# A change to a kernel

A Trainium2 kernel in raw Bass. Each change is traced through the code before it is run; then its result is given, and at the end why.

## The inputs

From the reference program:

~~~python
kernel_name = 'mk_gnn_preln_d4_gnn_r8_7a2d5b'
~~~

The reference program's inputs, by name, type and shape:

~~~text
x: float32 [6250, 160]
src: int32 [206250]
dst: int32 [206250]
edge_attr_12: float32 [206250, 12]
edge_attr_16: float32 [206250, 16]
edge_attr_4: float32 [206250, 4]
node_vec1: float32 [6250, 1]
L0_gnn_W_sc0: float32 [64, 64]
L0_gnn_W_sc1: float32 [32, 32]
L0_gnn_W_l1_0: float32 [64, 64]
L0_gnn_W_l1_1: float32 [32, 32]
L0_gnn_W_fc1: float32 [12, 100]
L0_gnn_W_fc2: float32 [100, 192]
L0_gnn_W_l2_0: float32 [96, 64]
L0_gnn_W_l2_1: float32 [96, 32]
L1_gnn_gamma_s: float32 [64]
L1_gnn_beta_s: float32 [64]
L1_gnn_gamma_v: float32 [32]
L1_gnn_Ws_src: float32 [64, 64]
L1_gnn_Wv_src: float32 [32, 32]
L1_gnn_Ws_dst: float32 [64, 64]
L1_gnn_Wv_dst: float32 [32, 32]
L1_gnn_W_rbf: float32 [16, 224]
L1_gnn_W_alpha: float32 [96, 64]
L1_gnn_alpha_dot: float32 [1, 4, 16]
L1_gnn_Ws_val: float32 [96, 64]
L1_gnn_Wv_val: float32 [128, 32]
L1_gnn_Wg: float32 [64, 32]
L1_gnn_w2_ss: float32 [64]
L1_gnn_w2_sv: float32 [64]
L1_gnn_w2_vs: float32 [32]
L1_gnn_w2_vv0: float32 [32]
L1_gnn_w2_vv1: float32 [32]
L1_gnn_Ws_vlin: float32 [96, 64]
L1_gnn_Wv_vlin: float32 [128, 32]
L1_gnn_Wps: float32 [64, 64]
L1_gnn_Wpv: float32 [32, 32]
L2_gnn_W1: float32 [64, 64]
L2_gnn_W2: float32 [32, 64]
L2_gnn_W3: float32 [64, 32]
L2_gnn_W4: float32 [32, 32]
L2_gnn_W5: float32 [32, 32]
L2_gnn_Ws: float32 [64, 64]
L2_gnn_Wv: float32 [32, 32]
L3_gnn_Wm_ss: float32 [64, 64]
L3_gnn_Wm_vv: float32 [32, 64]
L3_gnn_Wm_sv: float32 [64, 32]
L3_gnn_Wm_vs: float32 [32, 32]
L3_gnn_Lm_s: float32 [64, 64]
L3_gnn_Lm_v: float32 [32, 32]
L3_gnn_Wu_ss: float32 [64, 64, 64]
L3_gnn_Wu_vv: float32 [32, 32, 64]
L3_gnn_Wu_sv: float32 [64, 32, 32]
L3_gnn_Wu_vs: float32 [32, 64, 32]
L3_gnn_Lu_s: float32 [64, 64]
L3_gnn_Lu_v: float32 [32, 32]
~~~

## The kernel

This version passes the check below. Parts that the changes do not touch are left out, as marked.

~~~python
from contextlib import ExitStack, contextmanager
import concourse.bass as bass
from concourse import mybir
from concourse.alu_op_type import AluOpType as ALU
FP = mybir.dt.float32
BF = mybir.dt.bfloat16
I32 = mybir.dt.int32
ACT = mybir.ActivationFunctionType
AX = mybir.AxisListType.X
P = 128
G = 4
S, V = 64, 32
D = S + 3 * V
DX = D + 2 * V
NB = 7
# ... lines 16 to 21 stand in the diff
    return S + V * (c % 3)
def spread(ap, axis, n):
    ap = ap.unsqueeze(axis)
    shape = list(ap.shape)
    shape[axis] = n
    return ap.broadcast_to(shape)
def after(eng, sem, value):
    if isinstance(value, int) and value <= 0:
        return
    eng.wait_ge(sem, value)
# ... lines 32 to 37 left out
        mine.append(nc.alloc_semaphore(name=f"{tag}_{name}"))
# ... lines 39 to 42 left out
def weight_phase(nc, e):
    w = e.ins
    T, NT = e.T, e.NT
    loads, scales = [], []
# ... lines 47 to 91 left out
    for row, ws, wv in ((0, "L3_gnn_Lm_s", "L3_gnn_Lm_v"), (D, "L3_gnn_Wm_ss", "L3_gnn_Wm_vs")):
# ... lines 93 to 117 left out
    loads.append((e.wfc1[96:108, :], w["L0_gnn_W_fc1"]))
    loads.append((e.wfc2[:, :], w["L0_gnn_W_fc2"]))
    scales.append((e.wfc2[:, 0:2 * S + V], 100.0 ** -0.5))
# ... lines 121 to 135 stand in the diff
    loads.append((e.wsval[:, :], w["L1_gnn_Ws_val"]))
    loads.append((e.wvval[:, :], w["L1_gnn_Wv_val"]))
    for c in range(3):
# ... lines 139 to 161 left out
    with ExitStack() as ctx:
        hsel = ctx.enter_context(nc.sbuf_tensor("head_of_row", [P, H], FP))
        cleared = ctx.enter_context(nc.semaphore("weights_cleared"))
        loaded = ctx.enter_context(nc.semaphore("weights_loaded"))
        masks = ctx.enter_context(nc.semaphore("masks_made"))
        scaled = ctx.enter_context(nc.semaphore("weights_scaled"))
        block = ctx.enter_context(nc.Block())
# ... lines 169 to 176 left out
        def _(pool):
# ... lines 178 to 182 left out
            nc.gpsimd.affine_select(out=hsel[:, :], in_=hsel[:, :], compare_op=ALU.is_ge, fill=0.0,
                                    base=0, pattern=[[-V, H]], channel_multiplier=1).then_inc(masks, 1)
            pool.wait_ge(masks, 2)
            nc.gpsimd.affine_select(out=hsel[:, :], in_=hsel[:, :], compare_op=ALU.is_ge, fill=0.0,
                                    base=V - 1, pattern=[[V, H]], channel_multiplier=-1).then_inc(masks, 1)
        @block.vector
        def _(dve):
# ... lines 190 to 204 left out
            nc.vector.tensor_scalar(e.vl[:, 0:S], e.vl[:, 0:S], e.w2v[:, 0:1], 0.5 * C3, ALU.mult, ALU.mult)
            nc.vector.tensor_scalar(e.vl[:, S:S + V], e.vl[:, S:S + V], e.w2v[:, 1:2], 0.5, ALU.mult, ALU.mult)
            nc.vector.tensor_scalar(e.vl[:, S + V:], e.vl[:, S + V:], e.w2v[:, 2:3], 0.5 * 2.0 ** -0.5,
                                    ALU.mult, ALU.mult).then_inc(scaled, 1)
# ... lines 209 to 219 stand in the diff
FT = S + LOCAL + 1
def bucket_phase(nc, e):
    T, NBK, M = e.T, e.NT, e.M
    chunks = [(a, min(T, a + 404)) for a in range(0, T, 404)]
    wide = chunks[0][1]
    PIECE, BUFS = min(T, 64), 3
    pieces = [(a, min(T, a + PIECE)) for a in range(0, T, PIECE)]
    rows = M * G
    fill = min(rows, 32)
    fills = -(-rows // fill)
    with ExitStack() as ctx:
        def sb(name, shape, dt=FP):
            return ctx.enter_context(nc.sbuf_tensor(f"bucket_{name}", shape, dt))
        def ps(name):
            return ctx.enter_context(nc.psum_tensor(f"bucket_{name}", [P, 512], FP))
        sem = ctx.enter_context(semaphores(nc, "bucket"))
        rec = sb("records", [P, BUFS, PIECE, REC])
# ... lines 237 to 239 left out
        junk = sb("junk", [P, 2, T])
        counts, before, first = sb("counts", [P, NBK]), sb("before", [P, NBK]), sb("first", [P, NBK])
# ... lines 242 to 249 left out
        part_i, part_f = sb("part_i", [P, 1], I32), sb("part_f", [P, 1])
        row_i = sb("row_i", [P, P], I32)
        total, earlier, slots, first_of = ps("total"), ps("earlier"), ps("slots"), ps("first_of")
        ones_made, masks, dummy_made = sem("ones_made"), sem("masks"), sem("dummy_made")
        filled, filled2 = sem("filled"), sem("filled2")
        rec_loaded = [sem(f"loaded{b}") for b in range(BUFS)]
# ... lines 256 to 261 left out
        block = ctx.enter_context(nc.Block())
# ... lines 263 to 328 left out
        def _(dve):
            n_chain = [0]
            def chained(ins):
                n_chain[0] += 1
                ins.then_inc(chain, 1)
                dve.wait_ge(chain, n_chain[0])
            def set_local(k):
# ... lines 336 to 341 stand in the diff
                chained(nc.vector.tensor_copy(block_of[:, :], number[:, :]))
                for b in range(NBK):
                    after(dve, counted, NBK * r + b - 1)
                    nc.vector.scalar_tensor_tensor(
                        out=junk[:, b % 2, :], in0=block_of[:, :], scalar=float(b), in1=ones[:, :],
                        op0=ALU.is_equal, op1=ALU.mult, accum_out=counts[:, b:b + 1]).then_inc(counted, 1)
# ... lines 348 to 366 left out
            def place_chunk(r, c, done):
# ... lines 368 to 377 left out
                def put_there(k):
# ... lines 379 to 381 left out
                    nc.vector.tensor_copy(first[:, k:k + 1], run[:, k % 3, w - 1:w]).then_inc(put, 1)
# ... lines 383 to 398 left out
            nc.vector.memset(dummy[:, :, LOCAL:LOCAL + 1], -1.0).then_inc(dummy_made, 1)
# ... lines 400 to 402 left out
                set_local(k)
            dve.wait_ge(masks, 1)
# ... lines 405 to 411 stand in the diff
            for k in range(min(BUFS, len(pieces)), len(pieces)):
                set_local(k)
# ... lines 414 to 419 left out
            for k, (a, z) in enumerate(pieces):
                after(dve, rec2_stored[k % 2], 16 * (k // 2))
                to = rec2[:, k % 2, 0:z - a, :]
# ... lines 423 to 426 left out
                nc.vector.tensor_copy(to[:, :, REC2].bitcast(I32), place[:, a:z]).then_inc(rec2_made, 1)
def compose_phase(nc, e):
    with ExitStack() as ctx:
# ... lines 430 to 432 left out
        first = ctx.enter_context(nc.sbuf_tensor("compose_wT_a", [P, 4 * D], FP))
        rest = ctx.enter_context(nc.sbuf_tensor("compose_wT_b", [V, 4 * D], FP))
        turned = [ctx.enter_context(nc.psum_tensor(f"compose_T{k}", [P, 512], FP)) for k in range(4)]
# ... lines 436 to 438 left out
        block = ctx.enter_context(nc.Block())
# ... lines 440 to 467 left out
def linear_phase(nc, e, macros):
    W, HALF = 4 * D, 2 * D
    with ExitStack() as ctx:
        def sb(name, shape, dt=FP):
            return ctx.enter_context(nc.sbuf_tensor(f"lin_{name}", shape, dt))
        sem = ctx.enter_context(semaphores(nc, "lin"))
        rec, rows_g = sb("records", [P, U, G, REC]), sb("gathered", [P, U, G, D])
        eq, terms = sb("same_node", [P, 2, G, P]), sb("terms", [P, 2, G, 4, D])
        acc = sb("sums", [P, U, 2, HALF])
        total = [ctx.enter_context(nc.psum_tensor(f"lin_total{k}", [P, 2, 512], FP)) for k in range(2)]
        rec_loaded, gathered, stored = ([sem(f"{n}{b}") for b in range(U)]
                                        for n in ("rec_loaded", "gathered", "stored"))
        vec_made, act_made, summed, folded = sem("vec_made"), sem("act_made"), sem("summed"), sem("folded")
        acc_cleared, pool_passed = sem("acc_cleared"), sem("pool_passed")
        block = ctx.enter_context(nc.Block())
# ... lines 483 to 536 left out
        def _(act):
            def prepare(b, i):
# ... lines 539 to 541 left out
                for g in range(G):
                    for k in range(2, 4):
                        last = nc.scalar.activation(terms[:, b % 2, g, k, :], rows_g[:, b, g, :], ACT.Copy,
                                                    scale=rec[:, b, g, ATTR + k:ATTR + k + 1])
# ... lines 546 to 548 left out
        def _(pe):
            def sums(b, i):
# ... lines 551 to 565 left out
        def sb(name, shape, dt=FP):
            return ctx.enter_context(nc.sbuf_tensor(f"mes_{name}", shape, dt))
        sem = ctx.enter_context(semaphores(nc, "mes"))
        rec, terms = sb("records", [P, U, G, REC2]), sb("terms", [P, U, G, W])
        eq, along = sb("same_node", [P, 2, G, P]), sb("along", [P, G, 3, V])
        acc = sb("sums", [P, U, 2, HALF])
        total = [ctx.enter_context(nc.psum_tensor(f"mes_total{k}", [P, 2, 512], FP)) for k in range(2)]
        rec_loaded, gathered, stored = ([sem(f"{n}{b}") for b in range(U)]
                                        for n in ("rec_loaded", "gathered", "stored"))
        vec_made, act_made, summed, folded = sem("vec_made"), sem("act_made"), sem("summed"), sem("folded")
        acc_cleared, pool_passed, dot_chain = sem("acc_cleared"), sem("pool_passed"), sem("dot_chain")
        block = ctx.enter_context(nc.Block())
# ... lines 578 to 662 left out
        def sb(name, shape, dt=FP):
            return ctx.enter_context(nc.sbuf_tensor(f"mew_{name}", shape, dt))
        sem = ctx.enter_context(semaphores(nc, "mew"))
        rows_g, turned, out = sb("gathered", [P, BUFS, W]), sb("turned", [P, 2, 5 * P]), sb("out", [P, BUFS, D])
        T = [ctx.enter_context(nc.psum_tensor(f"mew_T{k}", [P, 1024], FP)) for k in range(2)]
        O = [ctx.enter_context(nc.psum_tensor(f"mew_o{k}", [P, 512], FP)) for k in range(2)]
        gathered, stored = ([sem(f"{n}{b}") for b in range(BUFS)] for n in ("gathered", "stored"))
        T_made, T_copied, O_made, O_copied = sem("T_made"), sem("T_copied"), sem("O_made"), sem("O_copied")
        block = ctx.enter_context(nc.Block())
# ... lines 672 to 720 left out
    loads, scales = [], []
# ... lines 722 to 731 left out
        block = ctx.enter_context(nc.Block())
# ... lines 733 to 749 left out
        def sb(name, shape, dt=FP):
            return ctx.enter_context(nc.sbuf_tensor(f"{tag}_{name}", shape, dt))
# ... lines 752 to 759 left out
        acc = [sb(f"acc{k}", [P, NB, in_w]) for k in range(in_n)]
# ... lines 761 to 790 left out
        block = ctx.enter_context(nc.Block())
# ... lines 792 to 849 left out
            def chained(j, ins):
                n_chain[0] += 1
                ins.then_inc(chain, 1)
                after(dve, chain, per_step * j + n_chain[0])
# ... lines 854 to 1047 left out
            def products(j, src, chunk_list, ready, T, E, M, O, mult):
                transpose(j, 0, src, chunk_list, ready, T, E)
                for t in range(NB):
                    if t + 1 < NB:
                        transpose(j, t + 1, src, chunk_list, ready, T, E)
                    after(pe, E, NB * j + t + 1)
                    after(pe, O, NB * j + t - 1 if t else NB * j)
                    mult(t).then_inc(M, 1)
# ... lines 1056 to 1148 left out
U = 4
def pipeline(eng, macros, *stages, depth=U):
    def slot(m, i=None):
        for ahead, f in stages:
            if i is not None:
                f((m + ahead) % depth, i + (m + ahead) // depth)
            elif 0 <= m + ahead < macros:
                f((m + ahead) % depth, (m + ahead) // depth)
    aheads = [ahead for ahead, _ in stages]
    for m in range(-max(aheads), depth):
        slot(m)
    with eng.Fori(1, macros // depth - 1) as i:
        for m in range(depth):
            slot(m, i)
    for m in range(macros - depth, macros - min(0, min(aheads))):
        slot(m)
def radial_phase(nc, e, macros):
    W = 2 * S + 2 * V
    AW = 384
    with ExitStack() as ctx:
        def sb(name, shape, dt=FP):
            return ctx.enter_context(nc.sbuf_tensor(f"rad_{name}", shape, dt))
# ... lines 1171 to 1174 left out
        feat, rec, turned = wide[:, :, :, 0:S], wide[:, :, :, S:], sb("turned", [P, 2, G * P])
        act_h, eq = sb("hidden", [100, 2, G * P]), sb("same_node", [P, 2, G, P])
        ws, wv2, wv3 = sb("weighted_s", [P, G, 2, S]), sb("weighted_v", [P, G, 3, V]), sb("dot_v", [P, G, 3, V])
        dots, mid = sb("dot_terms", [P, G, 3, V]), sb("messages", [P, 2, G, AW])
        acc = sb("sums", [P, U, AW])
        T, hid, pw = [ps(f"turned{b}") for b in range(2)], ps("hidden_linear"), ps("weights", 1024)
        total = [ps(f"total{b}") for b in range(2)]
        rec_loaded, gathered, stored = ([sem(f"{n}{b}") for b in range(U)]
# ... lines 1183 to 1187 left out
        acc_cleared, pool_passed, pe_passed = sem("acc_cleared"), sem("pool_passed"), sem("pe_passed")
        block = ctx.enter_context(nc.Block())
# ... lines 1190 to 1220 left out
        def _(dve):
# ... lines 1222 to 1226 left out
            def messages(b, i):
# ... lines 1228 to 1236 left out
                vec = src[:, :, S:D].rearrange("p g (c u) -> p g c u", c=3)
# ... lines 1238 to 1244 left out
                to = mid[:, b % 2, :, :]
# ... lines 1246 to 1279 left out
        def _(pe):
# ... lines 1281 to 1300 left out
            def sums(b, i):
# ... lines 1302 to 1308 left out
def attention_phase(nc, e, edge_macros, macros):
    NH = H * (HW + 1)
# ... lines 1311 to 1313 left out
    E1 = 2 * S + 8 * V
    with ExitStack() as ctx:
        def sb(name, shape, dt=FP):
            return ctx.enter_context(nc.sbuf_tensor(f"att_{name}", shape, dt))
        def ps(name, cols=512):
# ... lines 1319 to 1335 stand in the diff
        old, minus = sb("old_max", [P, H]), sb("minus_max", [P, 2, H])
        diff, fac, ex = sb("max_difference", [P, 2, H]), sb("factor", [P, 2, H]), sb("exps", [P, 2, G, H])
        z = sb("products", [P, G, 4, D])
        two, res = sb("half_sums", [P, G, 2, D]), sb("values", [P, G, D])
        pp, told, acc = sb("weighted_values", [P, G, NH]), sb("scaled_old", [P, NH]), sb("sums", [P, 2, NH])
        F = ps("front", 2048)
        B = [ps(f"back{k}") for k in range(4)]
        rec2_rest = sb("records2_rest", [P, max(rest, 1), REC2 + 1])
        rbf_loaded, row_loaded, gathered, stored = (
            [sem(f"{n}{b}") for b in range(2)] for n in ("rbf_loaded", "row_loaded", "gathered", "stored"))
# ... lines 1346 to 1358 stand in the diff
        def bank(k):
            return F[:, 512 * k:512 * k + 512]
        def heads(ap):
            return ap.rearrange("p (h w) -> p h w", h=H)
        @block.sync
        def _(sp):
            def load(b, i):
                after(sp, pp_done, U * i + (b - U + 1))
                sp.dma_start(rec[:, b, :, :], e.recs[bass.ds((U * i + b) * (G * P), G * P), :]
# ... lines 1368 to 1378 stand in the diff
            def load2(b, i):
                after(sp, rec2_sent[b], 16 * share[b] * i)
                sp.dma_start(rec2[:, b, 0:share[b], :].rearrange("p g r -> p (g r)"),
                             e.pre2[:, bass.ds((turn * i + sum(share[:b])) * (REC2 + 1), share[b] * (REC2 + 1))])\
# ... lines 1383 to 1390 left out
        def _(pool):
            def passed():
                pool.sem_inc(pool_passed, 1)
            def ends(b, i):
                m, c, q = U * i + b, b % 2, (U // 2) * i + b // 2
                pool.wait_ge(rec_loaded[b], 16 * (i + 1))
                after(pool, msg_done, m - 1)
                passed()
                for g in range(G):
                    for to, table, col in ((ga, e.tab_src, SRC), (gb, e.tab_dst, DST)):
                        pool.indirect_dma_start(
                            out=to[:, c, g, :], out_offset=None, in_=table[:, :],
                            in_offset=bass.IndirectOffsetOnAxis(ap=rec[:, b, g, col:col + 1].bitcast(I32), axis=0))\
                            .then_inc(gathered[c], 16)
            def send2(b, i):
                pool.wait_ge(rec2_loaded[b], 16 * (i + 1))
                passed()
                for g in range(share[b]):
                    pool.indirect_dma_start(
# ... lines 1410 to 1416 stand in the diff
                    pool.indirect_dma_start(
                        out=e.recs2[:, :], out_offset=bass.IndirectOffsetOnAxis(
# ... lines 1419 to 1423 left out
        @block.vector
        def _(dve):
# ... lines 1426 to 1479 stand in the diff
                nc.vector.tensor_tensor(dot[:], t1[:, :, 0], t1[:, :, 1], ALU.add).then_inc(f1_chain, 1)
                nc.vector.tensor_tensor(m1v[:, :, :, 0:S], spread(xs[:], 2, 3),
                                        spread(rec[:, b, :, ATTR + 1:ATTR + 4], 3, S), ALU.mult)
                dve.wait_ge(f1_chain, 3 * m + 3)
                nc.vector.tensor_tensor(m1v[:, :, :, S + V:], t2[:], t3[:], ALU.subtract)
# ... lines 1485 to 1512 stand in the diff
                    a = V * k
                    last = nc.vector.tensor_tensor(
# ... lines 1515 to 1554 stand in the diff
                    m, c, q = U * i + b, b % 2, (U // 2) * i + b // 2
# ... lines 1556 to 1570 stand in the diff
                for k in range(4):
                    act.wait_ge(T_done, 4 * m + k + 1)
                    after(act, vv_done if k else gate_done, m)
# ... lines 1574 to 1634 stand in the diff
            def values(b, i):
                m, c, q = U * i + b, b % 2, (U // 2) * i + b // 2
                pe.wait_ge(m1_done, m + 1)
                after(pe, tg_done, m)
                for k in range(4):
                    if k >= 2:
                        pe.wait_ge(evac, 4 * m + k - 1)
# ... lines 1642 to 1645 left out
                    last.then_inc(T_done, 1)
                pe.wait_ge(evac, 4 * m + 1)
                nc.tensor.matmul(bank(0), e.walval[:, :], m1t[0:S + V, 0, :], start=True, stop=True)\
                    .then_inc(al_done, 1)
                pe.wait_ge(evac, 4 * m + 3)
                nc.tensor.matmul(bank(2)[0:3 * V, :], e.wgc[:, :], m1t[0:S + V, 0, :], start=True, stop=True)\
                    .then_inc(gate_done, 1)
                pe.wait_ge(evac, 4 * m + 4)
                for k in range(3):
                    last = nc.tensor.matmul(bank(1)[V * k:V * k + V, :], e.wvval[:, :], m1t[:, 1 + k, :],
                                            start=True, stop=True)
                last.then_inc(vv_done, 1)
            def sums(b, i):
# ... lines 1659 to 1669 stand in the diff
    e.NT = ins["z_cols"].shape[1]
    e.T = ins["src_cols"].shape[1]
    e.NP = e.NT * P
    macros = e.T // G
# ... lines 1674 to 1684 left out
    e.ft = dram("features_ordered", [e.M * FT, G * P])
    with ExitStack() as ctx:
        def sb(name, shape, dt=FP):
            return ctx.enter_context(nc.sbuf_tensor(name, shape, dt))
# ... lines 1689 to 1693 left out
        with ExitStack() as edges:
            def sb(name, shape, dt=FP):
                return edges.enter_context(nc.sbuf_tensor(name, shape, dt))
            e.src, e.dst = (sb(n, [P, e.T], I32) for n in ("src", "dst"))
            e.y = sb("attr", [P, e.T, 4])
            e.w0, e.w1, e.w2 = pair("w0", 2 * D), pair("w1", 2 * DX), pair("w2", 4 * D)
# ... lines 1700 to 1713 stand in the diff
            weight_phase(nc, e)
            node_phase(nc, e, "n0", "x", "radial", ins["x_rows"], base[0], None, e.w0, [e.tab0])
# ... lines 1716 to 1725 left out
        def sb(name, shape, dt=FP):
            return ctx.enter_context(nc.sbuf_tensor(name, shape, dt))
# ... lines 1728 to 1740 left out
def _layout(inputs):
# ... lines 1742 to 1746 left out
    tiles = edges // P
# ... lines 1748 to 1780 left out
~~~

## The check

Each version is built for the chip and then run in the instruction-level simulator with its race detector on. The run must end, and the outputs must be finite and agree with the reference within bounds. A version can fail by a data race, a semaphore race, a deadlock, NaN or inf, wrong values, a read of memory that it has not written, or a refusal by the build. The simulator fills memory that was never written with NaN and refuses most reads of bytes that still belong to an earlier tile.

## Change 1, to the kernel above

~~~diff
--- before.py
+++ after.py
@@ -16,6 +16,7 @@
 H, HA, HV = 4, 16, 8
 HW = HA + 3 * HV
 NO_SCORE = -3.0e38
+FAR = 2.0 ** 50
 C3, C6 = 3.0 ** -0.5, 6.0 ** -0.5
 C32 = V ** -0.5
 def vcol(c):
@@ -121,15 +122,15 @@
     scales.append((e.wfc2[:, 2 * S + V:], 100.0 ** -0.5 * C3))
     def place_rbf(k, col, a, n):
         loads.append((e.wrbf[16 * k:16 * k + 16, col:col + n], w["L1_gnn_W_rbf"][:, a:a + n]))
-    place_rbf(0, 0, 0, S)
-    place_rbf(4, S, S, S)
+    place_rbf(2, 0, S, S)
+    place_rbf(0, S, 0, S)
     place_rbf(0, 2 * S, 2 * S, V)
-    for c in range(3):
-        place_rbf(1 + c, 2 * S + V + V * c, 2 * S + V, V)
-    for q, c in enumerate((1, 2, 0, 1)):
-        place_rbf(1 + c, 2 * S + 4 * V + V * q, 2 * S + 2 * V, V)
-    scales.append((e.wrbf[:, 2 * S + V:2 * S + 4 * V], C3))
-    scales.append((e.wrbf[:, 2 * S + 4 * V:], 2.0 ** -0.5))
+    radials, dots, crosses = 2 * S + V, 2 * S + V, 2 * S + 4 * V
+    for block, (k, first) in enumerate(((4, 2 * S + V), (5, 2 * S + V), (7, 2 * S + V),
+                                        (6, 2 * S + 2 * V), (7, 2 * S + 2 * V), (4, 2 * S + 2 * V), (5, 2 * S + 2 * V))):
+        place_rbf(k, radials + V * block, first, V)
+    scales.append((e.wrbf[:, dots:crosses], C3))
+    scales.append((e.wrbf[:, crosses:2 * S + 8 * V], 2.0 ** -0.5))
     for h in range(H):
         loads.append((e.walval[:, V * h:V * h + HA], w["L1_gnn_W_alpha"][:, HA * h:HA * h + HA]))
         loads.append((e.walval[:, V * h + HA:V * h + V], w["L1_gnn_Ws_val"][:, HA * h:HA * h + HA]))
@@ -209,11 +210,9 @@
             dve.wait_ge(scaled, 1)
             for c in range(3):
                 r = slice(V * c, V * c + V)
-                nc.vector.tensor_copy(e.mvv[r, V * c:V * c + V], e.vl[r, S:S + V])
-                at = (3 * V, D + 3 * V, 2 * D)[c]
-                nc.vector.tensor_copy(e.mvv[r, at:at + S], e.vl[r, 0:S])
-                at = D + V * ((c + 2) % 3)
-                nc.vector.tensor_copy(e.mvv[r, at:at + V], e.vl[r, S + V:])
+                nc.vector.tensor_copy(e.mvv[r, P * c:P * c + V], e.vl[r, S:S + V])
+                nc.vector.tensor_copy(e.mvv[r, P * c + V:P * c + V + S], e.vl[r, 0:S])
+                nc.vector.tensor_copy(e.mvv[r, P * c + V + S:P * c + P], e.vl[r, S + V:])
 REC, REC2 = 64, 8
 FEAT16, SRC, DST, LOCAL, ATTR, FEAT12, BY = 0, 16, 17, 18, 19, 32, 44
 SRC2, LOCAL2, ATTR2 = 0, 1, 2
@@ -336,6 +335,8 @@
                 a, z = pieces[k]
                 b = k % BUFS
                 dve.wait_ge(rec_loaded[b], 16 * (k // BUFS + 1))
+                minus = rec[:, b, 0:z - a, BY + 15:BY + 18]
+                nc.vector.tensor_scalar(minus, minus, -1.0, None, ALU.mult)
                 nc.vector.tensor_copy(rec[:, b, 0:z - a, LOCAL], number[:, a:z]).then_inc(local_ready, 1)
             def count_blocks(r, ids):
                 chained(nc.vector.tensor_scalar(number[:, :], ids[:, :], 7, None, ALU.arith_shift_right))
@@ -405,7 +406,8 @@
             nc.vector.tensor_copy(slot_f[:, :], slot_i[:, :])
             nc.vector.tensor_copy(part_f[:, :], part_i[:, :])
             nc.vector.tensor_copy(e.lane[:, :], row_i[:, :])
-            nc.vector.tensor_scalar(e.lane_col[:, :], part_i[:, :], float(P), None, ALU.add)
+            chained(nc.vector.tensor_scalar(e.lane_col[:, :], part_i[:, :], float(P), None, ALU.add))
+            nc.vector.tensor_scalar(e.lane_far[:, :], e.lane_col[:, :], -FAR, None, ALU.mult)
             starts_of(0, e.last_rows, e.same)
             for c in range(len(chunks)):
                 place_chunk(0, c, to_int)
@@ -1319,17 +1321,17 @@
             return ctx.enter_context(nc.psum_tensor(f"att_{name}", [P, cols], FP))
         sem = ctx.enter_context(semaphores(nc, "att"))
         rec, rec2 = sb("records", [P, U, G, REC]), sb("records2", [P, U, max(share), REC2 + 1])
-        rbf, row = sb("rbf", [80, 2, G * P]), sb("row", [P, 2, G * P])
+        rbf, row = sb("rbf", [P, 2, G * P]), sb("row", [P, 2, G * P])
         ga, gb = sb("from_src", [P, 2, G, DX]), sb("from_dst", [P, 2, G, DX])
-        msg, xs = sb("msg", [P, G, DX]), sb("weighted_s", [P, G, S])
+        msg, xs = sb("msg", [P, 2, G, DX]), sb("weighted_s", [P, G, S])
         t1, t2, t3 = (sb(f"product{k}", [P, G, 3, V]) for k in range(3))
         dot = sb("dot", [P, G, V])
         m1s, m1v = sb("m1_s", [P, G, S + V]), sb("m1_v", [P, G, 3, P])
         m1t = sb("m1_T", [P, 4, G * P])
-        raw, lk = sb("alpha_val", [P, G * P]), sb("leaky", [P, 2, G * P])
+        lk = sb("leaky", [P, 2, G * P])
         tv, vst = sb("tanh_s", [P, G * P]), sb("gated_s", [P, 2, G * P])
         tg, vvt = sb("tanh_gate", [3 * V, G * P]), sb("gated_v", [3 * V, 2, G * P])
-        eq = sb("same_node", [P, 2, G, P])
+        eq = sb("same_node", [P, U, G, P])
         other, eq_t = sb("other_node", [P, 2, G * P]), sb("same_node_T", [P, 2, G * P])
         junk = sb("masked", [P, 2, G * P])
         nosame, top = sb("new_block", [P, macros]), sb("max", [P, 2, H])
@@ -1346,13 +1348,13 @@
         rec_loaded, rec2_loaded, rec2_sent = (
             [sem(f"{n}{b}") for b in range(U)] for n in ("rec_loaded", "rec2_loaded", "rec2_sent"))
         rest_loaded, rest_sent = sem("rest_loaded"), sem("rest_sent")
-        (pool_passed, dve_passed, cmp_done, eqT_done, msg_done, w1_done, f1_chain, m1_done, T_done, evac, al_done, vv_done,
-         gate_done, raw_done, tv_done, vst_done, tg_done, cd_done, spread_done, max_done, old_done, diff_done,
+        (pool_passed, dve_passed, cmp_done, other_done, eqT_done, msg_done, w1_done, f1_chain, m1_done, T_done, evac, al_done, vv_done,
+         gate_done, lk_done, tv_done, vst_done, tg_done, vvt_done, spread_done, max_done, old_done, diff_done,
          dd_done, ex_done, fac_done, pk_done, z_copied, back_chain, pp_done, sums_done, merged, start_done) = (
              sem(n) for n in (
-                 "pool_passed", "dve_passed", "compared", "same_T_made", "msg_made", "w1_made", "front_chain", "m1_made",
-                 "m1_turned", "m1_copied", "alpha_val_made", "vv_made", "gate_made", "raw_copied", "tanh_made",
-                 "gated_s_made", "tanh_gate_made", "activated", "scores_spread", "max_made", "old_max_made",
+                 "pool_passed", "dve_passed", "compared", "other_made", "same_T_made", "msg_made", "w1_made", "front_chain", "m1_made",
+                 "m1_turned", "m1_copied", "alpha_val_made", "vv_made", "gate_made", "leaky_made", "tanh_made",
+                 "gated_s_made", "tanh_gate_made", "gated_v_made", "scores_spread", "max_made", "old_max_made",
                  "difference_made", "scores_made", "exps_made", "factor_made", "products_made", "products_copied",
                  "back_chain", "weighted_made", "summed", "merged", "start_done"))
         block = ctx.enter_context(nc.Block())
@@ -1368,11 +1370,12 @@
                              .rearrange("(p g) r -> p g r", p=P)).then_inc(rec_loaded[b], 16)
             def load_turned(b, i):
                 m, c = U * i + b, b % 2
-                after(sp, cmp_done, m - 1)
+                after(sp, other_done, m - 1)
                 sp.dma_start(row[:, c, :], e.ft[bass.ds(m * FT + (FT - 1), 1), :].broadcast_to([P, G * P]))\
                     .then_inc(row_loaded[c], 16)
                 after(sp, w1_done, m - 1)
-                sp.dma_start(rbf[:, c, :], e.ft[bass.ds(m * FT, 80), :]).then_inc(rbf_loaded[c], 16)
+                for to, of, n in ((0, 0, 16), (V, S, 16), (2 * V, 16, V), (3 * V, V, V)):
+                    sp.dma_start(rbf[to:to + n, c, :], e.ft[bass.ds(m * FT + of, n), :]).then_inc(rbf_loaded[c], 16)
             def store(b, i):
                 sp.wait_ge(merged, U * i + (b + 1))
                 sp.dma_start(e.slots1[bass.ds((U * i + b) * P, P), :], acc[:, b % 2, :]).then_inc(stored[b % 2], 16)
@@ -1410,7 +1413,7 @@
                         out=e.recs2[:, :], out_offset=bass.IndirectOffsetOnAxis(
                             ap=rec2[:, b, g, REC2:REC2 + 1].bitcast(I32), axis=0),
                         in_=rec2[:, b, g, 0:REC2], in_offset=None).then_inc(rec2_sent[b], 16)
-            pipeline(pool, macros, (2, ends), (0, send2), depth=U)
+            pipeline(pool, macros, (3, ends), (0, send2), depth=U)
             if rest:
                 pool.wait_ge(rest_loaded, 16)
                 for g in range(rest):
@@ -1426,54 +1429,58 @@
             def merge(b, i):
                 m, c, q = U * i + b, b % 2, (U // 2) * i + b // 2
                 dve.wait_ge(sums_done, m + 1)
-                dve.wait_ge(back_chain, 4 * m + 4)
+                dve.wait_ge(back_chain, 5 * m + 5)
                 after(dve, stored[c], 16 * q)
-                nc.vector.tensor_tensor(acc[:, c, :], told[:, :], B[3][:, 0:NH], ALU.add).then_inc(merged, 1)
-            def maxima(b, i):
+                nc.vector.tensor_tensor(acc[:, c, :], told[:, :], bank(3)[:, 0:NH], ALU.add).then_inc(merged, 1)
+            def head_maximum(m, c, h):
+                dve.wait_ge(spread_done, H * m + h + 1)
+                after(dve, max_done, H * m + h - 1)
+                dve.sem_inc(dve_passed, 1)
+                nc.vector.tensor_tensor_reduce(junk[:, h % 2, :], B[h][:, :], other[:, c, :], 1.0,
+                                               old[:, h:h + 1], ALU.subtract, ALU.max,
+                                               top[:, c, h:h + 1]).then_inc(max_done, 1)
+            def first_maxima(b, i):
                 m, c, q = U * i + b, b % 2, (U // 2) * i + b // 2
                 after(dve, max_done, H * m)
                 after(dve, diff_done, m)
                 cols = bass.ds(m, 1)
                 nc.vector.tensor_scalar(old[:, :], top[:, 1 - c, :], e.same[:, cols], nosame[:, cols],
                                         ALU.mult, ALU.add).then_inc(old_done, 1)
+                dve.wait_ge(other_done, m + 1)
                 dve.wait_ge(old_done, m + 1)
-                for h in range(H):
-                    dve.wait_ge(spread_done, H * m + h + 1)
-                    after(dve, max_done, H * m + h - 1)
-                    dve.sem_inc(dve_passed, 1)
-                    nc.vector.tensor_tensor_reduce(junk[:, h % 2, :], B[h][:, :], other[:, c, :], 1.0,
-                                                   old[:, h:h + 1], ALU.add, ALU.max,
-                                                   top[:, c, h:h + 1]).then_inc(max_done, 1)
+                head_maximum(m, c, 0)
+                head_maximum(m, c, 1)
+            def last_maxima(b, i):
+                m, c, q = U * i + b, b % 2, (U // 2) * i + b // 2
+                head_maximum(m, c, 2)
+                head_maximum(m, c, 3)
                 dve.wait_ge(max_done, H * m + H)
                 after(dve, fac_done, m - 1)
                 nc.vector.tensor_scalar(minus[:, c, :], top[:, c, :], -1.0, None, ALU.mult)
                 nc.vector.tensor_tensor(diff[:, c, :], old[:, :], top[:, c, :], ALU.subtract).then_inc(diff_done, 1)
+            def ends(b, i):
+                m, c, q = U * i + b, b % 2, (U // 2) * i + b // 2
+                dve.wait_ge(rec_loaded[b], 16 * (i + 1))
+                after(dve, sums_done, m - U + 1)
+                nc.vector.tensor_tensor(eq[:, b], spread(e.lane[:, :], 1, G), spread(rec[:, b, :, LOCAL], 2, P),
+                                        ALU.is_equal).then_inc(cmp_done, 1)
+                dve.wait_ge(gathered[c], 32 * G * (q + 1))
+                after(dve, m1_done, m - 1)
+                nc.vector.tensor_tensor(msg[:, c], ga[:, c], gb[:, c], ALU.add).then_inc(msg_done, 1)
             def message(b, i):
                 m, c, q = U * i + b, b % 2, (U // 2) * i + b // 2
-                dve.wait_ge(row_loaded[c], 16 * (q + 1))
-                dve.wait_ge(rec_loaded[b], 16 * (i + 1))
-                after(dve, sums_done, m - 1)
-                after(dve, dd_done, m - 1)
-                after(dve, eqT_done, m - 1)
-                nc.vector.tensor_scalar(other[:, c, :], row[:, c, :], e.lane_col[:, 0:1], NO_SCORE,
-                                        ALU.not_equal, ALU.mult)
-                nc.vector.tensor_tensor(eq[:, c], spread(e.lane[:, :], 1, G), spread(rec[:, b, :, LOCAL], 2, P),
-                                        ALU.is_equal).then_inc(cmp_done, 1)
-                dve.wait_ge(gathered[c], 32 * G * (q + 1))
-                after(dve, m1_done, m)
-                nc.vector.tensor_tensor(msg[:], ga[:, c], gb[:, c], ALU.add).then_inc(msg_done, 1)
                 dve.wait_ge(msg_done, m + 1)
                 dve.wait_ge(w1_done, m + 1)
                 after(dve, T_done, 4 * m)
                 w = F[:, :].rearrange("p (g w) -> p g w", g=G)
-                vec = msg[:, :, S:DX].rearrange("p g (c u) -> p g c u", c=5)
+                vec = msg[:, c, :, S:DX].rearrange("p g (c u) -> p g c u", c=5)
                 turned = w[:, :, 2 * S + 4 * V:E1].rearrange("p g (c u) -> p g c u", c=4)
-                nc.vector.tensor_tensor(xs[:], w[:, :, S:2 * S], msg[:, :, 0:S], ALU.mult)
+                nc.vector.tensor_tensor(xs[:], w[:, :, 0:S], msg[:, c, :, 0:S], ALU.mult)
                 nc.vector.tensor_tensor(t1[:], w[:, :, 2 * S + V:2 * S + 4 * V].rearrange("p g (c u) -> p g c u", c=3),
                                         vec[:, :, 0:3], ALU.mult).then_inc(f1_chain, 1)
                 nc.vector.tensor_tensor(t2[:], turned[:, :, 1:4], vec[:, :, 1:4], ALU.mult)
                 nc.vector.tensor_tensor(t3[:], turned[:, :, 0:3], vec[:, :, 2:5], ALU.mult).then_inc(f1_chain, 1)
-                nc.vector.tensor_tensor(m1s[:, :, 0:S], w[:, :, 0:S], msg[:, :, 0:S], ALU.mult)
+                nc.vector.tensor_tensor(m1s[:, :, 0:S], w[:, :, S:2 * S], msg[:, c, :, 0:S], ALU.mult)
                 nc.vector.tensor_tensor(m1v[:, :, :, S:S + V], spread(w[:, :, 2 * S:2 * S + V], 2, 3), vec[:, :, 0:3],
                                         ALU.mult)
                 dve.wait_ge(f1_chain, 3 * m + 1)
@@ -1485,28 +1492,29 @@
                 nc.vector.tensor_tensor(m1s[:, :, S:], dot[:], t1[:, :, 2], ALU.add).then_inc(m1_done, 1)
             def combine(b, i):
                 m, c, q = U * i + b, b % 2, (U // 2) * i + b // 2
-                dve.wait_ge(z_copied, 4 * m + 4)
                 after(dve, pp_done, m)
-                zt = z[:].rearrange("p g t (c u) -> p g (t c) u", u=V)
-                nc.vector.tensor_tensor(zt, zt, spread(rec[:, b, :, BY:BY + 20], 3, V), ALU.mult)\
-                    .then_inc(back_chain, 1)
+                for k in range(2):
+                    dve.wait_ge(z_copied, 4 * m + 2 * k + 2)
+                    zt = z[:, 2 * k:2 * k + 2].rearrange("p g t (c u) -> p g (t c) u", u=V)
+                    nc.vector.tensor_tensor(zt, zt, spread(rec[:, b, 2 * k:2 * k + 2, BY:BY + 20], 3, V), ALU.mult)\
+                        .then_inc(back_chain, 1)
                 dve.wait_ge(fac_done, m + 1)
                 after(dve, merged, m)
                 nc.vector.tensor_scalar(fac[:, c, :], fac[:, c, :], e.same[:, bass.ds(m, 1)], None, ALU.mult)\
                     .then_inc(back_chain, 1)
-                dve.wait_ge(back_chain, 4 * m + 1)
+                dve.wait_ge(back_chain, 5 * m + 2)
                 nc.vector.tensor_tensor(two[:], z[:, :, 0:2], z[:, :, 2:4], ALU.add).then_inc(back_chain, 1)
-                dve.wait_ge(back_chain, 4 * m + 2)
+                dve.wait_ge(back_chain, 5 * m + 3)
                 nc.vector.tensor_tensor(heads(told[:, :]), heads(acc[:, 1 - c, :]), spread(fac[:, c, :], 2, HW + 1),
                                         ALU.mult)
-                dve.wait_ge(back_chain, 4 * m + 3)
+                dve.wait_ge(back_chain, 5 * m + 4)
                 nc.vector.tensor_tensor(res[:], two[:, :, 0], two[:, :, 1], ALU.add).then_inc(back_chain, 1)
                 dve.wait_ge(ex_done, m + 1)
                 after(dve, sums_done, m)
                 pv = pp[:].rearrange("p g (h w) -> p g h w", h=H)
                 exs = ex[:, c]
                 nc.vector.tensor_copy(pv[:, :, :, HW], exs)
-                dve.wait_ge(back_chain, 4 * m + 4)
+                dve.wait_ge(back_chain, 5 * m + 5)
                 nc.vector.tensor_tensor(pv[:, :, :, 0:HA], res[:, :, 3 * V:].rearrange("p g (h a) -> p g h a", h=H),
                                         spread(exs, 3, HA), ALU.mult)
                 for k in range(3):
@@ -1515,40 +1523,42 @@
                         pv[:, :, :, HA + HV * k:HA + HV * k + HV],
                         res[:, :, a:a + V].rearrange("p g (h a) -> p g h a", h=H), spread(exs, 3, HV), ALU.mult)
                 last.then_inc(pp_done, 1)
-            def activated(b, i):
+            def gated(b, i):
                 m, c, q = U * i + b, b % 2, (U // 2) * i + b // 2
-                dve.wait_ge(raw_done, m + 1)
-                after(dve, dd_done, m - 1)
-                nc.vector.scalar_tensor_tensor(out=lk[:, c, :], in0=raw[:, :], scalar=0.2, in1=raw[:, :],
-                                               op0=ALU.mult, op1=ALU.max).then_inc(cd_done, 1)
                 dve.wait_ge(vv_done, m + 1)
                 dve.wait_ge(tg_done, m + 1)
                 after(dve, pk_done, 4 * (m - 1))
-                nc.vector.scalar_tensor_tensor(out=vvt[:, c, :], in0=tg[:, :], scalar=1.0, in1=F[0:3 * V, 512:1024],
-                                               op0=ALU.add, op1=ALU.mult).then_inc(cd_done, 1)
+                nc.vector.scalar_tensor_tensor(out=vvt[:, c, :], in0=tg[:, :], scalar=1.0, in1=bank(1)[0:3 * V, :],
+                                               op0=ALU.add, op1=ALU.mult).then_inc(vvt_done, 1)
             nc.vector.memset(acc[:, 1, :], 0.0)
             nc.vector.memset(top[:, 1, :], 0.0)
             nc.vector.tensor_scalar(nosame[:, :], e.same[:, 0:macros], -1.0, -NO_SCORE, ALU.add, ALU.mult)\
                 .then_inc(start_done, 1)
             dve.wait_ge(start_done, 1)
-            pipeline(dve, macros, (-1, merge), (0, maxima), (1, message), (0, combine), (1, activated), depth=U)
+            pipeline(dve, macros, (0, first_maxima), (-1, merge), (0, last_maxima), (1, message), (2, ends), (0, combine),
+                     (1, gated), depth=U)
         @block.scalar
         def _(act):
             def same_t(b, i):
                 m, c, q = U * i + b, b % 2, (U // 2) * i + b // 2
-                act.wait_ge(cmp_done, m + 1)
+                act.wait_ge(row_loaded[c], 16 * (q + 1))
+                after(act, max_done, H * (m - 1))
+                after(act, eqT_done, m - 1)
+                nc.scalar.activation(other[:, c, :], row[:, c, :], ACT.Square, bias=e.lane_far[:, 0:1], scale=FAR)\
+                    .then_inc(other_done, 1)
+                act.wait_ge(other_done, m + 1)
                 after(act, dd_done, m - 1)
-                nc.scalar.activation(eq_t[:, c, :], other[:, c, :], ACT.Relu, bias=1.0).then_inc(eqT_done, 1)
+                nc.scalar.activation(eq_t[:, c, :], other[:, c, :], ACT.Relu, bias=1.0, scale=-1.0).then_inc(eqT_done, 1)
             def factor(b, i):
                 m, c, q = U * i + b, b % 2, (U // 2) * i + b // 2
                 act.wait_ge(diff_done, m + 1)
-                after(act, back_chain, 4 * (m - 1))
+                after(act, back_chain, 5 * (m - 1))
                 nc.scalar.activation(fac[:, c, :], diff[:, c, :], ACT.Exp).then_inc(fac_done, 1)
             def exps(b, i):
                 m, c, q = U * i + b, b % 2, (U // 2) * i + b // 2
                 act.wait_ge(dd_done, m + 1)
                 after(act, pp_done, m - 1)
-                nc.scalar.activation(ex[:, c].rearrange("p g h -> p (g h)"), B[2][:, 0:G * H], ACT.Exp)\
+                nc.scalar.activation(ex[:, c].rearrange("p g h -> p (g h)"), B[3][:, 0:G * H], ACT.Exp)\
                     .then_inc(ex_done, 1)
             def bring(tiles):
                 def f(b, i):
@@ -1556,15 +1566,16 @@
                     for t in tiles:
                         act.wait_ge(pk_done, 4 * m + t + 1)
                         if t == 0:
-                            after(act, back_chain, 4 * (m - 1) + 3)
-                        o = B[t % 2]
-                        to = z[:, t].rearrange("p k w -> p (k w)")
-                        nc.scalar.copy(to[:, 3 * V:3 * D], o[:, V:3 * D - 2 * V])
-                        nc.scalar.copy(to[:, 0:3 * V].rearrange("p (c u) -> p c u", c=3), spread(o[:, 0:V], 1, 3))
-                        nc.scalar.copy(to[:, 3 * D + 3 * V:], o[:, 3 * D - 2 * V:3 * D])
-                        nc.scalar.mul(to[:, 3 * D:3 * D + 2 * V], o[:, 9 * V:11 * V], -1.0)
-                        nc.scalar.mul(to[:, 3 * D + 2 * V:3 * D + 3 * V], o[:, 8 * V:9 * V], -1.0)\
-                            .then_inc(z_copied, 1)
+                            after(act, back_chain, 5 * (m - 1) + 4)
+                        o, to = B[t % 3][:, :].rearrange("p (k w) -> p k w", k=4), z[:, t]
+                        vec = to[:, :, 0:3 * V].rearrange("p k (c u) -> p k c u", c=3)
+                        nc.scalar.copy(to[:, :, 3 * V:], o[:, :, V:V + S])
+                        nc.scalar.copy(vec[:, 0], spread(o[:, 0, 0:V], 1, 3))
+                        nc.scalar.copy(vec[:, 1], o[:, 1:4, 0:V])
+                        nc.scalar.copy(vec[:, 2, 0:2], o[:, 2:4, V + S:])
+                        nc.scalar.copy(vec[:, 2, 2], o[:, 1, V + S:])
+                        nc.scalar.copy(vec[:, 3, 0], o[:, 3, V + S:])
+                        nc.scalar.copy(vec[:, 3, 1:3], o[:, 1:3, V + S:]).then_inc(z_copied, 1)
                 return f
             def values(b, i):
                 m, c, q = U * i + b, b % 2, (U // 2) * i + b // 2
@@ -1574,61 +1585,78 @@
                     n = P if k else S + V
                     nc.scalar.copy(m1t[0:n, k, :], bank(2 + k % 2)[0:n, :]).then_inc(evac, 1)
                 act.wait_ge(al_done, m + 1)
-                after(act, cd_done, 2 * m - 1)
-                nc.scalar.copy(raw[:, :], bank(0)).then_inc(raw_done, 1)
+                after(act, dd_done, m - 1)
+                nc.scalar.activation(lk[:, c, :], bank(0), ACT.Prelu, alpha=0.2).then_inc(lk_done, 1)
                 after(act, vst_done, m)
                 nc.scalar.activation(tv[:, :], bank(0), ACT.Tanh, scale=0.5).then_inc(tv_done, 1)
                 act.wait_ge(gate_done, m + 1)
-                after(act, cd_done, 2 * m)
+                after(act, vvt_done, m)
                 nc.scalar.activation(tg[:, :], bank(2)[0:3 * V, :], ACT.Tanh, scale=0.5).then_inc(tg_done, 1)
                 act.wait_ge(tv_done, m + 1)
                 after(act, pk_done, 4 * (m - 1))
                 nc.scalar.activation(vst[:, c, :], tv[:, :], ACT.Copy, bias=1.0).then_inc(vst_done, 1)
-            pipeline(act, macros, (1, same_t), (0, factor), (0, bring(range(0, 2))), (0, exps),
-                     (0, bring(range(2, G))), (1, values), depth=U)
+            pipeline(act, macros, (1, same_t), (0, factor), (0, bring(range(0, 3))), (0, exps),
+                     (0, bring(range(3, G))), (1, values), depth=U)
         @block.tensor
         def _(pe):
             def spread_scores(b, i):
                 m, c, q = U * i + b, b % 2, (U // 2) * i + b // 2
-                pe.wait_ge(cd_done, 2 * m + 1)
+                pe.wait_ge(lk_done, m + 1)
                 after(pe, z_copied, 4 * m)
                 after(pe, ex_done, m)
-                after(pe, merged, m)
                 for h in range(H):
                     r = slice(V * h, V * h + V)
                     nc.tensor.matmul(B[h][:, :], e.ad[r, :], lk[r, c, :], start=True, stop=True)\
                         .then_inc(spread_done, 1)
             def radial(b, i):
                 m, c, q = U * i + b, b % 2, (U // 2) * i + b // 2
-                pe.wait_ge(rbf_loaded[c], 16 * (q + 1))
-                after(pe, cd_done, 2 * m)
+                pe.wait_ge(rbf_loaded[c], 64 * (q + 1))
+                after(pe, vvt_done, m)
+                after(pe, tv_done, m)
                 after(pe, evac, 4 * m)
-                for g in range(G):
-                    last = nc.tensor.matmul(bank(g)[:, 0:E1], rbf[:, c, g * P:(g + 1) * P], e.wrbf[:, :],
-                                            start=True, stop=True)
+                after(pe, merged, m - 1)
+                for r in range(4):
+                    for t in range(G):
+                        k = (t + r) % 4
+                        n, (a, z) = (V, 16)[k < 2], ((S, 2 * S + V), (0, S), (), (2 * S + 3 * V, 2 * S + 6 * V))[k] or (0, 0)
+                        rows = slice(V * k, V * k + n)
+                        o, w = bank(t), e.wrbf[rows, :]
+                        if k == 2:
+                            def parts(ap):
+                                return ap[:, 2 * S + V:2 * S + V + 320].rearrange("p (j u) -> p j u", j=2)[:, :, 0:2 * V]
+                            o, w = parts(o), parts(w)
+                        else:
+                            o, w = o[:, a:z], w[:, a:z]
+                        last = nc.tensor.matmul(o, rbf[rows, c, t * P:(t + 1) * P], w, start=True, stop=True)
                 last.then_inc(w1_done, 1)
-            def products(tiles):
-                def f(b, i):
-                    m, c, q = U * i + b, b % 2, (U // 2) * i + b // 2
-                    pe.wait_ge(cd_done, 2 * m + 2)
-                    pe.wait_ge(vst_done, m + 1)
-                    for t in tiles:
-                        tile = slice(t * P, (t + 1) * P)
-                        if t < 2:
-                            pe.wait_ge(max_done, H * m + t + 1)
-                        else:
-                            pe.wait_ge(z_copied, 4 * m + t - 1)
-                        o = B[t % 2]
-                        nc.tensor.matmul(o[:, 0:3 * V], vst[:, c, tile], e.mvs[:, :], start=True, stop=True)
-                        nc.tensor.matmul(o[:, 3 * V:3 * D], vvt[:, c, tile], e.mvv[:, :], start=True, stop=True)\
-                            .then_inc(pk_done, 1)
-                return f
+            def first_products(b, i):
+                m, c, q = U * i + b, b % 2, (U // 2) * i + b // 2
+                pe.wait_ge(vvt_done, m + 1)
+                pe.wait_ge(vst_done, m + 1)
+                pe.wait_ge(max_done, H * m + 3)
+                for t in range(3):
+                    nc.tensor.matmul(B[t][:, 0:S + V], vst[:, c, t * P:(t + 1) * P], e.mvs[:, :], start=True, stop=True)
+                for r in range(3):
+                    for t in range(3):
+                        k = (t + r) % 3
+                        rows = slice(V * k, V * k + V)
+                        mm = nc.tensor.matmul(B[t][:, P * (k + 1):P * (k + 2)], vvt[rows, c, t * P:(t + 1) * P],
+                                              e.mvv[rows, P * k:P * (k + 1)], start=True, stop=True)
+                        if r == 2:
+                            mm.then_inc(pk_done, 1)
+            def last_products(b, i):
+                m, c, q = U * i + b, b % 2, (U // 2) * i + b // 2
+                pe.wait_ge(z_copied, 4 * m + 1)
+                tile = slice(3 * P, 4 * P)
+                nc.tensor.matmul(B[0][:, 0:S + V], vst[:, c, tile], e.mvs[:, :], start=True, stop=True)
+                nc.tensor.matmul(B[0][:, P:4 * P], vvt[:, c, tile], e.mvv[:, :], start=True, stop=True)\
+                    .then_inc(pk_done, 1)
             def scores(b, i):
                 m, c, q = U * i + b, b % 2, (U // 2) * i + b // 2
                 pe.wait_ge(diff_done, m + 1)
                 pe.wait_ge(eqT_done, m + 1)
                 for g in range(G):
-                    o, tile = B[2][:, H * g:H * g + H], slice(g * P, (g + 1) * P)
+                    o, tile = B[3][:, H * g:H * g + H], slice(g * P, (g + 1) * P)
                     nc.tensor.matmul(o, lk[:, c, tile], e.ad4[:, :], start=True, stop=False)
                     last = nc.tensor.matmul(o, eq_t[:, c, tile], minus[:, c, :], start=False, stop=True)
                 last.then_inc(dd_done, 1)
@@ -1659,11 +1687,11 @@
                 m, c, q = U * i + b, b % 2, (U // 2) * i + b // 2
                 pe.wait_ge(pp_done, m + 1)
                 for t in range(G):
-                    last = nc.tensor.matmul(B[3][:, 0:NH], eq[:, c, t, :], pp[:, t, :],
+                    last = nc.tensor.matmul(bank(3)[:, 0:NH], eq[:, b, t, :], pp[:, t, :],
                                             start=t == 0, stop=t == G - 1)
                 last.then_inc(sums_done, 1)
-            pipeline(pe, macros, (0, spread_scores), (1, radial), (0, products((0, 1))), (0, scores),
-                     (0, products((2, 3))), (1, values), (0, sums), depth=U)
+            pipeline(pe, macros, (1, radial), (0, first_products), (0, scores), (0, last_products), (1, values),
+                     (1, spread_scores), (0, sums), depth=U)
 def gnn_program(nc, ins, out):
     e = Env()
     e.ins = ins
@@ -1700,14 +1728,14 @@
             e.w2o = pair("w2_out", D)
             e.w1o = (sb("w1_out_a", [80, D]), sb("w1_out_b", [80, D]))
             e.w0s, e.w0v = sb("w0_out_s", [S + V, S]), sb("w0_out_v", [S + V, V])
-            e.wfc1, e.wfc2, e.wrbf = sb("w_fc1", [P, 100]), sb("w_fc2", [100, 192]), sb("w_rbf", [80, 384])
+            e.wfc1, e.wfc2, e.wrbf = sb("w_fc1", [P, 100]), sb("w_fc2", [100, 192]), sb("w_rbf", [P, 512])
             e.walval, e.wvval, e.wg = sb("w_alpha_val", [S + V, 2 * S]), sb("w_val_v", [P, V]), sb("w_gate", [S, 3 * V])
             e.wsval, e.wgc = sb("w_val_s", [S + V, S]), sb("w_gate_composed", [S + V, 3 * V])
             e.adcol, e.ad4, e.ad = sb("alpha_dot", [P, 1]), sb("alpha_dot_heads", [P, H]), sb("alpha_dot_spread", [P, P])
             e.gamma_s, e.beta_s, e.gamma_v = sb("gamma_s", [P, S]), sb("beta_s", [P, S]), sb("gamma_v", [P, 3 * V])
             e.mvs, e.mvv = sb("value_s", [P, 3 * V]), sb("value_v", [3 * V, 12 * V])
             e.w2s, e.vl, e.w2v = sb("w2_s", [P, 2]), sb("vlin_v", [3 * V, 2 * S]), sb("w2_v", [3 * V, 3])
-            e.lane_col = sb("lane_col", [P, 1])
+            e.lane_col, e.lane_far = sb("lane_col", [P, 1]), sb("lane_far", [P, 1])
             e.last_rows, e.lane, e.same = sb("last_rows", [P, e.NT], I32), sb("lane", [P, P]), sb("same_block", [P, e.M])
             e.w2c, e.w3c = sb("w2_composed", [P, 5, D]), sb("w3_stacked", [P, 5, D])
             e.last_rows2, e.same2 = sb("last_rows2", [P, e.NT], I32), sb("same_block2", [P, e.M])
~~~

### Trace

1. Inventory.
- Constant `FAR`.
- `wrbf` loads: new 16-row units and column order. `mvv` is laid out in three 128-column blocks.
- `set_local` negates record columns BY+15:BY+18.
- `lane_far` is added next to `lane_col`.
- Attention buffers: `rbf` 128 rows, `msg` 2 slots, `raw` gone, `eq` U slots.
- Semaphores: `other_done`, `lk_done`, `vvt_done` in; `raw_done`, `cd_done` out.
- SP: four rbf loads. Pool: `ends` 3 ahead.
- DVE: maxima split, `ends` split from `message`, chain of 5, merge from bank(3), `gated`.
- ACT: makes `other`, Prelu for `lk`, seven copies in `bring`, tiles 0..2 then 3.
- PE: row-tiled radial, products split 3+1, `spread_scores` one ahead, sums into bank(3).
- `w_rbf` [P, 512].

2. Are the rbf rows and weights aligned? The old units were 0 = first block, 1..3 = the three directional ones, 4 = raw. The loads `((0, 0, 16), (V, S, 16), (2 * V, 16, V), (3 * V, V, V))` put old unit 0 in new unit 0, old 4 in 2, old 1,2 in 4,5 and old 2,3 in 6,7. Dots use (4,5,7) = old 1,2,3. Crosses use (6,7,4,5) = old 2,3,1,2, the old (1,2,0,1)+1. `xs` now reads columns 0:S, raw unit with W[S:2S]; `m1s` reads S:2S, unit 0 with W[0:S]. Agreement.

3. Do the radial matmuls cover all 384 columns? k=0: rows 0:16, columns 64:160. k=1: rows 32:48, 0:64. k=2: rows 64:96, view 160:480 in two halves of 160, first 64 of each: 160:224 and 320:384. Units 4 and 5 own exactly 160, 192, 320 and 352. k=3: rows 96:128, 224:320, blocks 2,3,4 (units 7,6,7). Complete and disjoint. Column 480 fits in 512 of both `wrbf` and the bank. Every matmul has `start=True` and none accumulates, so cleared bits do no harm. Off-unit zeros, such as unit 5 in 160:192, need the clearing of `wrbf`; that code is left out. The old full-K matmul needed such zeros too, but the extent of the clear cannot be seen.

4. Row tiles in one bank: `k = (t + r) % 4` gives four consecutive matmuls four banks. Then (bank 0, k=1) follows (bank 0, k=0) four instructions later. The Trainium skill's PSUM page warns that different row tiles may not write one bank simultaneously. Lengths are 96, 64, 128, 96, so could k=1 become free while bank 0 is still written? The tensor engine page measures matmul ends in program order: (bank 1, k=1) ends no earlier than (bank 0, k=0), and (bank 0, k=1) needs row group 1 afterwards. That narrows the hazard; a small doubt about overlap remains. `first_products` uses equal 128-column pieces three apart, so the same argument holds more easily.

5. Value layout. `mvv` rows c now hold [vv_c 32, s_c 64, cross_c 32]. Old z block 2 was cross1, cross2, cross0, s1; block 3 was -cross2, -cross0, -cross1, s2. The new copies give `vec[:, 2, 0:2]` = o[2:4] = cross1, cross2; `vec[:, 2, 2]` = cross0; `vec[:, 3, 0]` = o[3] = cross2; `vec[:, 3, 1:3]` = o[1:3] = cross0, cross1. The minus signs move to BY+15..17, which multiply z block 3's three vector parts. `set_local` applies them before the LOCAL copy that increments `local_ready`, with its load waited. Whether another phase reads BY is in left-out lines.

6. Mask arithmetic. `Square(FAR*row - FAR*lane)` is exactly 0 on a match. With row -1 and lane 127 it is (128·2^50)^2 = 2^114, finite. A miss is at least 2^100. `ALU.subtract` gives score minus that. For a lane without edges top is about -1e30 or lower, and `old - top` stays finite. `Relu(1 - other)` gives 1 or 0, and 0 times minus is 0. `lane_col` is chained before `lane_far` reads it, so no stale read. Values hold.

7. `other` slots: same_t(m) waits `row_loaded[c]` 16(q+1), then `max_done` H(m-1), so the maxima of m-2 have read the slot. SP reloads `row` after `other_done` m-1. `rbf_loaded` collects 4·16 = 64 per macro; reload waits `w1_done` m-1, so increments of m+2 follow the wait of m. No mix.

8. Chain of five: macro 0: z halves 1, 2, factor 3, two 4, res 5. `two` waits 2, `told` 3, `res` 4, `pp` 5. Macro 1 shifts by 5. ACT's z overwrite waits 5(m-1)+4, after `two` of m-1. `z_copied` 4m+2 then 4m+4 match tile halves.

9. Bank(3). PE slot m: radial(m+1), products(m), scores(m), values(m+1), spread(m+1), sums(m). values(m+1) waits `evac` 4(m+1)+4 before its last matmuls, so bank 3 is copied out before sums(m). radial(m+2) waits `merged` m+1, that is merge(m). Bank 0: `tv_done`; it follows the Prelu on ACT. Bank 1: `vvt_done`, which also follows `tg` on bank 2. Closed for m=0 (no waits), middle and last trips.

10. B banks. spread(m+1) waits `z_copied` 4(m+1) and `ex_done` m+1, so B[0..2] and B[3] are free. first_products waits `max_done` 4m+3, which covers B[0..2]; scores waits `diff_done` m+1, which follows head 3. last_products waits `z_copied` 4m+1 for B[0]. `pk_done` rises 3+1 = 4.

11. Deadlock? DVE slot m: first_maxima(m) needs spread(m), PE slot m-1; merge(m-1) needs sums(m-1), same PE slot, whose pp is DVE slot m-1. radial(m+1) needs merge(m-1), which precedes message(m+1). ends(m+2) needs Pool slot m-1, whose load waits pp of m-2 and whose gather waits `msg_done` m+1, from DVE slot m-2. combine(m) needs ACT bring, which needs last_products(m), before values(m+1). gated(m+1) comes after values, and sums(m) only needs combine(m). At the start: Pool ends(0), ends(1), ends(2) wait 0, 0, 1, met by DVE slot -2. No cycle in printed lines; SP's stage offsets are left out.

12. Slots: `eq[b]` waits `sums_done` m-3; `msg[c]` waits `m1_done` m-1; `lk[c]` waits `dd_done` m-1, and spread(m-2) is earlier on PE. `minus[c]` is rewritten after spread(m) scores are read, later than scores(m-2) on PE. The record slot reload waits for pp of m-4. All ordered.

13. Legality: 33 names for 33 semaphores; B and F total 8 banks. Prelu with alpha 0.2 reproduces max(0.2x, x). `merge` and `gated` each have one PSUM input. The space growth is about 3584+4096+512-2048 bytes, small. `tensor_scalar` in place uses identical patterns.

14. Weighing: no fault is established. The riskiest new access is the sums write to bank(3), shared with radial and transposes; `after(pe, merged, m - 1)` and the wait on `evac` 4m+4 close it. Remaining doubts are row tiles sharing a bank, the unseen clearing of `wrbf`, and unseen SP offsets. The forecast is a pass.

Verdict before the run: it passes the check (chance of passing: 80 in 100).

### Result

The version failed with a data race.

~~~text
PsumBankConflict: PSUM bank conflict (core 0): PE WRITE(att_front) and the earlier PE WRITE(att_front) both use PSUM bank 0, partitions 0-31, and nothing orders them: the earlier instruction is PE instruction #6947 and engine PE is only synchronized with PE instructions through #6946. PSUM collision: two Tensor Engine matmuls from different row tiles (stationary operands at SBUF partitions 0 and 32, tiling mode 32x128) write the same PSUM bank quadrant (partitions 0-127 and 0-127) without ordering. The PE array runs different row tiles of one tiling mode concurrently; on trn2 this is NRT error 1004 (PSUM_COLLISION) at 4 or more fp32 columns per matmul and silently wrong sums at 1-2 columns.
Prior Instruction I-14777 :  PE Matmult wait:S[att_rbf_loaded0]>=64 out=[dt.float32@att_front_set+64:[[2048, 128], [1, 96]]] in=[dt.float32@w_rbf_set+64:[[512, 16], [1, 96]], dt.float32@att_rbf_set:[[1024, 16], [1, 128]]] start_tensor_calc=True stop_tensor_calc=True tile_size=(32, 128) tile_position=(0, 0) 
Current Instruction I-14781 :  PE Matmult out=[dt.float32@att_front_set:[[2048, 128], [1, 64]]] in=[dt.float32@w_rbf_set+16384:[[512, 16], [1, 64]], dt.float32@att_rbf_set+32768:[[1024, 16], [1, 128]]] start_tensor_calc=True stop_tensor_calc=True tile_size=(32, 128) tile_position=(32, 0) 
~~~

## Trying a fix

Step 4 raised this hazard but dismissed it: #6947 writes `att_front` bank 0 from row tile 0 (k=0), I-14781 from tile 32 (k=1), synchronized only through #6946. In-order ends are no wait. Each round needs a completion wait before the next, in `radial` and likewise in `first_products`.

~~~diff
--- before.py
+++ after.py
@@ -1358,4 +1358,5 @@
                  "difference_made", "scores_made", "exps_made", "factor_made", "products_made", "products_copied",
                  "back_chain", "weighted_made", "summed", "merged", "start_done"))
+        radial_turn, product_turn = sem("radial_turn"), sem("product_turn")
         block = ctx.enter_context(nc.Block())
         def bank(k):
@@ -1617,4 +1618,6 @@
                 after(pe, merged, m - 1)
                 for r in range(4):
+                    if r:
+                        pe.wait_ge(radial_turn, 3 * m + r)
                     for t in range(G):
                         k = (t + r) % 4
@@ -1629,4 +1632,6 @@
                             o, w = o[:, a:z], w[:, a:z]
                         last = nc.tensor.matmul(o, rbf[rows, c, t * P:(t + 1) * P], w, start=True, stop=True)
+                    if r < 3:
+                        last.then_inc(radial_turn, 1)
                 last.then_inc(w1_done, 1)
             def first_products(b, i):
@@ -1638,4 +1643,6 @@
                     nc.tensor.matmul(B[t][:, 0:S + V], vst[:, c, t * P:(t + 1) * P], e.mvs[:, :], start=True, stop=True)
                 for r in range(3):
+                    if r:
+                        pe.wait_ge(product_turn, 2 * m + r)
                     for t in range(3):
                         k = (t + r) % 3
@@ -1645,4 +1652,6 @@
                         if r == 2:
                             mm.then_inc(pk_done, 1)
+                        elif t == 2:
+                            mm.then_inc(product_turn, 1)
             def last_products(b, i):
                 m, c, q = U * i + b, b % 2, (U // 2) * i + b // 2
~~~

Each wait covers the previous round's last matmul, and so all before it; inside a round the banks differ. Counts rise 3 per macro in `radial` and 2 in `first_products`, each wait preceding the next increment. `w1_done` and `pk_done` keep their counts. Risks are two more semaphores, the full-height `vst` products ahead of row tiles in one bank, being of another tiling mode, and a hidden fault in unprinted lines. A pass is more likely than not. Chance of passing: 77 in 100.

The patched version stopped with an error in the simulator.

~~~text
NotImplementedError: the simulator doesn't model ACTIVATE function Prelu
~~~

### A second try, on top of the first

The bank conflict is no longer reported: a first Prelu needs `al_done`, `m1_done` and so the first `radial`, so the run got past those row tiles. `first_products` needs the leaky values and was not yet reached. A second fault now shows: the change's line in `values`, `nc.scalar.activation(lk[:, c, :], bank(0), ACT.Prelu, alpha=0.2)`, uses a function that the simulator does not model. Step 13 checked only its arithmetic. A repair can form max(0.2x, x) from operations the kernel already used. One Vector instruction cannot take bank 0 for both inputs, as only one may lie in PSUM. So Scalar copies the bank into `lk[:, c, :]`, counted by `raw_done`, and Vector applies the leaky step there in place and raises `lk_done`. No `raw` buffer is needed.

~~~diff
--- before.py
+++ after.py
@@ -1358,5 +1358,5 @@
                  "difference_made", "scores_made", "exps_made", "factor_made", "products_made", "products_copied",
                  "back_chain", "weighted_made", "summed", "merged", "start_done"))
-        radial_turn, product_turn = sem("radial_turn"), sem("product_turn")
+        radial_turn, product_turn, raw_done = sem("radial_turn"), sem("product_turn"), sem("raw_copied")
         block = ctx.enter_context(nc.Block())
         def bank(k):
@@ -1527,4 +1527,7 @@
             def gated(b, i):
                 m, c, q = U * i + b, b % 2, (U // 2) * i + b // 2
+                dve.wait_ge(raw_done, m + 1)
+                nc.vector.scalar_tensor_tensor(out=lk[:, c, :], in0=lk[:, c, :], scalar=0.2, in1=lk[:, c, :],
+                                               op0=ALU.mult, op1=ALU.max).then_inc(lk_done, 1)
                 dve.wait_ge(vv_done, m + 1)
                 dve.wait_ge(tg_done, m + 1)
@@ -1588,5 +1591,5 @@
                 act.wait_ge(al_done, m + 1)
                 after(act, dd_done, m - 1)
-                nc.scalar.activation(lk[:, c, :], bank(0), ACT.Prelu, alpha=0.2).then_inc(lk_done, 1)
+                nc.scalar.copy(lk[:, c, :], bank(0)).then_inc(raw_done, 1)
                 after(act, vst_done, m)
                 nc.scalar.activation(tv[:, :], bank(0), ACT.Tanh, scale=0.5).then_inc(tv_done, 1)
~~~

Scalar still waits for `dd_done` before overwriting a slot, and Tensor still waits for `lk_done`. In slot m, `gated` of m + 1 follows `combine` of m, whose products precede `spread_scores` of m + 1 on Tensor, so the new step closes no cycle. It adds one semaphore and no buffer. Bank 0 stays guarded by `tv_done`. The remaining risk is a fault hidden so far in the products, the mask or the merge. Chance of passing: 76 in 100.

The patched version passed the check.

The pass confirms that the round waits and the in-place leaky step are accepted together; no run tested the waits of `first_products` alone, and the patched version was not run on a chip. The patch cures the bank conflict. The Prelu stop was a limit of the simulator, and no message shows that Prelu is wrong on a chip; there the patch only makes the version one that the check can run. A bank needs only its own previous tile finished, so each round wait orders somewhat more than needed. The leaky step moves back to Vector, which gives up the Scalar-only Prelu.

## Why change 1 failed

The deciding rule is in the Trainium skill's PSUM page: different row tiles may not write one bank at the same time, and software must order them. In `radial` the old kernel used one 80-row matmul per bank, so no bank there had a second row tile. A chip would be exposed too: these writes are far wider than 4 columns. The second rule is the check's own: a version may use only activation functions that its simulator models.

The trace in hindsight. Step 4 went wrong. It cited the rule and then took it for nearly met: "(bank 1, k=1) ends no earlier than (bank 0, k=0), and (bank 0, k=1) needs row group 1 afterwards." It assumed that the second matmul of a row group starts only after the first has finished writing. The tensor engine page says the opposite for back-to-back matmuls, whose drain overlaps the next fill. Ordered ends do not keep two writes apart either. A matmul distance of four is not synchronization, and the printed rounds contain no `wait_ge`.

The same step let `first_products` pass "more easily" by the same argument. The patched version adds waits there as well. Step 14 then listed the row tiles as a leftover doubt, although step 4 already held the decisive fact. It named the sums write to bank(3) as the riskiest new access, and no run reported that one.

Step 13 asked whether Prelu gives the right values, but not whether the simulator models it. The second run stopped there, and the patched version has no Prelu, so its pass does not test that step's arithmetic. The recounted numbers in steps 3 and 8 stand.

To carry over. When a change splits a matmul into row tiles, list for each PSUM bank and 32-partition quadrant which row tiles of one tiling mode write it, and require a completion wait, direct or through another engine, or an explicit drain between two different ones. Rotation over banks, disjoint columns and in-order completion do not replace that wait or drain. When a change brings in a new activation function, ask also whether the check can run it.
